# A change to a kernel

A Trainium2 kernel in raw Bass. Each change is traced through the code before it is run; then its result is given, and at the end why.

## The inputs

The reference program's inputs, by name, type and shape:

~~~text
L0_attn_hidden_states: float32 [2, 512, 512]
L0_attn_in_proj_w: float32 [18560, 512]
L0_attn_conv_w: float32 [10240, 1, 4]
L0_attn_conv_b: float32 [10240]
L0_attn_dt_bias: float32 [128]
L0_attn_A_log: float32 [128]
L0_attn_D: float32 [128]
L0_attn_norm_weight: float32 [8192]
L0_attn_out_proj_w: float32 [512, 8192]
L0_ffn_W: float32 [512, 512]
L0_ffn_b: float32 [512]
L0_ffn_A: float32 [64, 512]
L0_ffn_B: float32 [512, 64]
L0_ffn_gate_w: float32 [4, 512]
L0_ffn_gate_b: float32 [4]
~~~

## The kernel

This version passes the check below. Parts that the changes do not touch are left out, as marked.

~~~python
from contextlib import ExitStack
import numpy as np
import concourse.bass as bass
from concourse import mybir
F32 = mybir.dt.float32
F32R = mybir.dt.float32r
ALU = mybir.AluOpType
ACT = mybir.ActivationFunctionType
AXX = mybir.AxisListType.X
P = 128
NB, L, HID = 2, 512, 512
HEADS, HD, STATE, GROUPS, TAPS = 128, 64, 128, 8, 4
INTER = HEADS * HD
GN = GROUPS * STATE
KT = HID // P
NJ = L // P
NS = NJ - 1
STEPS = INTER // P
PER_GROUP = STEPS // GROUPS
EPS = 1e-5
RANKS = (8, 16, 32, 64)
MAXR = RANKS[-1]
NR = len(RANKS)
AG = MAXR + NR
UNITS = 2 * GROUPS + STEPS
# ... lines 26 to 47 left out
def mixer_kernel(nc, x, w_step, w_bc, w_dtag, w_out, par, headpar, w_ffn, w_b, b_ffn, b_gate, out):
    with ExitStack() as ctx:
# ... lines 50 to 55 left out
        ident = sb("ident", [P, P])
        causal = sb("causal", [P, P])
        ones = sb("ones", [P, 1])
# ... lines 59 to 69 left out
        ct = sb("ct", [P, GROUPS, L])
        btok = sb("btok", [P, GROUPS, NS, P])
# ... lines 72 to 83 left out
        ec_row = sb("ec_row", [P, 2, NS * P])
        mt = sb("mt", [P, 2, 2, L])
        cv = sb("cv", [P, 2, L])
        h2 = sb("h2", [P, 2, L])
        xt = sb("xt", [P, NJ, P])
        xd = sb("xd", [P, NS, P])
        S = sb("S", [P, NS, P])
        yo = sb("yo", [P, NS * P])
        tg = sb("tg", [P, L])
        sg = sb("sg", [P, 2, L])
        xg = sb("xg", [P, 2, L])
# ... lines 95 to 97 left out
        sqa = sb("sqa", [P, L])
        ms = sb("ms", [P, NJ])
# ... lines 100 to 122 left out
        seen = sb("seen", [P, NR, NJ])
        dab, dm, de = cs_row[:, 0, 0], cs_row[:, 0, 1], cs_row[:, 1, 0]
        dz, dw, dh, dden = sg[:, 0], sg[:, 1], tg[:, :], dab
        csT, dtT, ecT = xg[:, 0], xg[:, 1], tg[:, :]
        dec, dtd = yo[:, :], S[:, :, :].rearrange("p c k -> p (c k)")
        def bank(name):
# ... lines 129 to 135 stand in the diff
        ld_rawo = [sem(f"ld_rawo{i}") for i in range(2)]
        ld_cs = [sem(f"ld_cs{i}") for i in range(2)]
        ld_ec = [sem(f"ld_ec{i}") for i in range(2)]
        st_cs, st_out = sem("st_cs"), sem("st_out")
        pv, pa, pp, pe_ = sem("pro_dve"), sem("pro_act"), sem("pro_pool"), sem("pro_pe")
        a_ffn, p_ffn = sem("a_ffn"), sem("p_ffn")
        a_tap, a_th, a_tg, a_rl, a_ex, a_s1, a_xh, a_sq, a_wh, a_wn, a_woh, a_bt = (sem(n) for n in (
            "a_tap", "a_th", "a_tg", "a_rl", "a_ex", "a_s1", "a_xh", "a_sq", "a_wh", "a_wn", "a_woh", "a_bt"))
        p_wl, p_wol, p_xl, p_sqa, p_rr = (sem(n) for n in ("p_wl", "p_wol", "p_xl", "p_sqa", "p_rr"))
        v_tap, v_h2, v_x, v_xd, v_m, v_s, v_y1, v_off, v_add, v_xg, v_sg, v_g, v_ms, v_acc = (sem(n) for n in (
            "v_tap", "v_h2", "v_x", "v_xd", "v_m", "v_s", "v_y1", "v_off", "v_add", "v_xg", "v_sg", "v_g", "v_ms",
            "v_acc"))
        t_b, t_c, t_gm, t_bt, t_hs, t_g, t_t, t_st, t_d, t_off, t_out, t_ss = (sem(n) for n in (
            "t_b", "t_c", "t_gm", "t_bt", "t_hs", "t_g", "t_t", "t_st", "t_d", "t_off", "t_out", "t_ss"))
        def did(n, per=1, k=None):
            return n * per + (CR + (per if k is None else k))
        def landed(n):
            return 16 * (n // 2 + 1)
        def squares(b, m):
            return CR + (b * STEPS + m + 1) - (b * STEPS + m) // PER_GROUP - 1
# ... lines 156 to 158 left out
        def has(m):
            return 0 <= m < STEPS
# ... lines 161 to 164 left out
        def step(b, m):
            return b * LOADS + 1 + GROUPS + m
        def width(n):
            return KT * (P + AG) if n % LOADS == 0 else 2 * KT * P
        def chunk(c):
            return slice(P * c, P * (c + 1))
        block = ctx.enter_context(nc.Block())
        @block.sync
        def _(sp):
# ... lines 174 to 181 left out
            def load(n):
                r = n % LOADS
                src = w_dtag if r == 0 else w_bc[r - 1] if r <= GROUPS else w_step[r - 1 - GROUPS]
                sp.wait_ge(p_wl, did(n - 2))
                sp.dma_start(raw[:, n % 2, 0:width(n)], src).then_inc(ld_raw[n % 2], 16)
# ... lines 187 to 190 left out
            for b in range(NB):
                sp.wait_ge(t_d, did(b * STEPS - 1))
# ... lines 193 to 207 left out
                for m in range(-2, STEPS):
# ... lines 209 to 214 left out
                    if has(m + 1):
                        sp.wait_ge(a_ex, did(n - 1))
# ... lines 217 to 219 left out
                    if has(m):
                        sp.wait_ge(v_off, did(n - 2))
                        for h in range(2):
                            sp.dma_start(ec_row[HD * h:HD * (h + 1), m % 2, :],
                                         ec_dram[b, 2 * m + h:2 * m + h + 1, P:L].broadcast_to([HD, NS * P])) \
                                .then_inc(ld_ec[m % 2], 16)
            store(NB - 1)
            sp.wait_ge(st_out, NB * 16)
        @block.scalar
        def _(act):
            start(act, (a_tap, a_th, a_tg, a_rl, a_ex, a_s1, a_xh, a_sq, a_wh, a_wn, a_woh, a_bt))
            act.wait_ge(ld_const, 80)
            act.activation(nA[:, 0:1], hp[:, 1:2], ACT.Exp).then_inc(scaled, 1)
            def split_hi(n):
                act.wait_ge(ld_raw[n % 2], landed(n))
                act.activation(wh[:, n % 2, 0:width(n)], raw[:, n % 2, 0:width(n)], ACT.Copy).then_inc(a_wh, 1)
            def last_tap(un, u, src):
                act.wait_ge(v_h2, did(un - 2))
                act.activation(cv[:, u, :], src[:, :], ACT.Identity, bias=par_sb[:, un % UNITS, TAPS:TAPS + 1],
                               scale=par_sb[:, un % UNITS, TAPS - 1:TAPS]).then_inc(a_tap, 1)
            def tanh_conv(un, u, dst):
                act.wait_ge(v_tap, did(un, 3))
                act.activation(dst[:, :], cv[:, u, :], ACT.Tanh, scale=0.5).then_inc(a_th, 1)
            def rises(b, m, h):
                for j in range(NJ):
                    e = act.activation(mt[:, m % 2, h, chunk(j)], cs_row[:, m % 2, h, chunk(j)], ACT.Relu,
                                       bias=cs_tok[:, b, j, 2 * m + h:2 * m + h + 1], scale=-1.0)
                e.then_inc(a_rl, 1)
            def token_hi(b, j):
                act.wait_ge(pe_, b * PRO_PE + j + 1)
                act.activation(xTh[:, b, :, chunk(j)], bank_t[j % 2][:, :].rearrange("p (k t) -> p k t", k=KT),
                               ACT.Copy).then_inc(pa, 1)
            def split_ffn(b):
                act.wait_ge(ld_ffn, 16 * b + 16)
                act.wait_ge(t_g, did(b * STEPS - 1))
                act.activation(whf[b], raw_f, ACT.Copy).then_inc(a_ffn, 1)
            def take_b(b, g):
                act.wait_ge(t_bt, did(b * GROUPS + g))
                act.activation(btok[:, g], bo[3][:, 0:NS * P].rearrange("p (c k) -> p c k", c=NS),
                               ACT.Copy).then_inc(a_bt, 1)
            for b in range(NB):
# ... lines 261 to 268 left out
                act.activation(dab, bh[:, :], ACT.Abs, bias=hp[:, 0:1]).then_inc(pa, 1)
                act.wait_ge(pa, b * PRO_ACT + ACT_ABS)
                act.activation(de, dab, ACT.Exp, scale=-1.0).then_inc(pa, 1)
# ... lines 272 to 274 left out
                act.activation(ag[:, :, :].rearrange("p j c -> p (j c)"), bg[:, 0:NJ * AG], ACT.Copy).then_inc(pa, 1)
                split_hi(bc(b, 1))
                act.wait_ge(pv, b * PRO_DVE + PRO_DVE_SC)
                act.activation(ex[:, :, :], sc[:, :, :], ACT.Exp).then_inc(pa, 1)
                act.wait_ge(pv, b * PRO_DVE + PRO_DVE_CS)
                act.activation(ecT, csT, ACT.Exp).then_inc(pa, 1)
# ... lines 281 to 285 left out
                act.activation(uT, by[0:MAXR, :], ACT.Copy).then_inc(pa, 1)
                for g in range(GROUPS):
# ... lines 288 to 290 left out
                    last_tap(b * UNITS + 2 * g + 1, 1, bank_c[g % 2])
                    split_hi(bc(b, g + 2))
                    tanh_conv(b * UNITS + 2 * g, 0, bank_b[g % 2])
                    tanh_conv(b * UNITS + 2 * g + 1, 1, bank_c[g % 2])
                    if g >= 2:
                        take_b(b, g - 2)
                    if g == 4:
                        act.wait_ge(pe_, b * PRO_PE + PE_CS)
                        act.activation(cs_tok[:, b], bo[0][:, :].rearrange("p (j h) -> p j h", j=NJ), ACT.Copy)
                        act.activation(dt_tok[:, b], bo[1][:, :].rearrange("p (j h) -> p j h", j=NJ), ACT.Copy) \
                            .then_inc(pa, 1)
                    if g == 5:
                        act.wait_ge(pe_, b * PRO_PE + PE_TABD)
                        act.activation(dd_tok[:, b], bo[0][:, 0:NS * P].rearrange("p (j h) -> p j h", j=NS), ACT.Copy)
                        act.activation(cd_bc[:, b], bo[1][:, 0:(NS - 1) * P].rearrange("p (j h) -> p j h", j=NS - 1),
# ... lines 306 to 315 stand in the diff
                        else:
                            act.wait_ge(p_sqa, squares(b, m - 3))
                            act.activation(sq[:, :], xg[:, u, :], ACT.Square).then_inc(a_sq, 1)
                    if has(m):
# ... lines 320 to 358 stand in the diff
        @block.gpsimd
        def _(pool):
            start(pool, (p_wl, p_wol, p_xl, p_sqa, p_rr))
            pool.memset(ident[:, :], 0.0).then_inc(const_ok, 1)
            pool.memset(causal[:, :], 0.25).then_inc(const_ok, 1)
            pool.memset(ones[:, :], 1.0).then_inc(const_ok, 1)
# ... lines 365 to 367 left out
            pool.affine_select(out=ident[:, :], in_=ident[:, :], compare_op=ALU.not_equal, fill=1.0, base=0,
# ... lines 369 to 372 left out
            def scale_consts():
                pool.wait_ge(scaled, 1)
                pool.tensor_scalar(nA[:, 1:2], nA[:, 0:1], -1.0, 1.0, ALU.mult, ALU.mult).then_inc(scaled, 1)
# ... lines 376 to 379 left out
            def split_lo(n):
                pool.wait_ge(a_wh, did(n))
                for part in pieces(width(n)):
                    e = pool.tensor_tensor(wl[:, n % 2, part], raw[:, n % 2, part], wh[:, n % 2, part].bitcast(F32),
                                           ALU.subtract)
                e.then_inc(p_wl, 1)
            def rms(g):
                pool.wait_ge(v_ms, did(g))
                pool.tensor_tensor(rr[:, :], ms[:, :], minus_half[:, :], ALU.pow).then_inc(p_rr, 1)
# ... lines 389 to 391 left out
            for b in range(NB):
                if b == 0:
# ... lines 394 to 396 left out
                    split_lo(dtag(0))
# ... lines 398 to 401 left out
                if b == 0:
                    split_lo(bc(0, 0))
                pool.wait_ge(pv, b * PRO_DVE + PRO_DVE_XN)
                for j in range(NJ):
                    for part in pieces(HID):
                        e = pool.tensor_tensor(acc[:, b, j, part], acc[:, b, j, part], b_row[:, part], ALU.add)
                e.then_inc(pp, 1)
                for g in range(1, GROUPS):
# ... lines 410 to 416 stand in the diff
                        for part in pieces(L):
                            e = pool.tensor_tensor(xl[:, u, part], xg[:, u, part], xh[:, u, part].bitcast(F32),
                                                   ALU.subtract)
                        e.then_inc(p_xl, 1)
                        if (m - 2) % PER_GROUP:
                            pool.wait_ge(a_sq, did(n - 2))
                            pool.wait_ge(p_sqa, squares(b, m - 3))
# ... lines 424 to 439 stand in the diff
            start(pe, (t_b, t_c, t_gm, t_bt, t_hs, t_g, t_t, t_st, t_d, t_off, t_out, t_ss))
            pe.wait_ge(const_ok, CONST)
            def three(dst, lhs, rhs, stop=True):
                pairs = [(lhs[a], rhs[c]) for a, c in ((0, 0), (0, 1), (1, 0))]
                for n, (a, c) in enumerate(pairs):
                    for k in range(KT):
                        mm = pe.matmul(dst, a(k), c(k), start=(n == 0 and k == 0),
                                       stop=(stop and n == 2 and k == KT - 1))
                return mm
            def weights(w, u, kind):
                return lambda k: w[:, u, (kind * KT + k) * P:(kind * KT + k + 1) * P]
            def tokens(t, b, j=None):
                return lambda k: t[:, b, k, :] if j is None else t[:, b, k, chunk(j)]
            def project(dst, b, u, kind):
                return three(dst[:, :], (weights(wh, u, kind), weights(wl, u, kind)), (tokens(xTh, b), tokens(xTl, b)))
            def turn_tokens(b, j):
                pe.wait_ge(pv, b * PRO_DVE + (PRO_DVE_VAR + j + 1 if j < 2 else PRO_DVE_XN + j - 1))
                for k in range(KT):
                    mm = pe.transpose(bank_t[j % 2][:, chunk(k)], xn[:, j, chunk(k)], ident[:, :])
                mm.then_inc(pe_, 1)
# ... lines 460 to 464 left out
            def project_ag(b):
                cols = lambda k: slice(KT * P + AG * k, KT * P + AG * (k + 1))
                for j in range(NJ):
                    mm = three(bg[:, AG * j:AG * (j + 1)], (tokens(xTh, b, j), tokens(xTl, b, j)),
                               tuple((lambda k, w=w: w[:, dtag(b) % 2, cols(k)]) for w in (wh, wl)))
                mm.then_inc(pe_, 1)
            def project_ffn(b):
                pe.wait_ge(p_ffn, b + 1)
                pe.wait_ge(v_acc, did(b * GROUPS - 1, NJ))
                for j in range(NJ):
                    mm = three(bo[j][:, :], (tokens(xTh, b, j), tokens(xTl, b, j)),
                               tuple((lambda k, w=w: w[:, HID * k:HID * (k + 1)]) for w in (whf[b], wlf[b])), stop=False)
                mm.then_inc(pe_, 1)
            def scores(b, g):
# ... lines 479 to 481 left out
                pe.wait_ge(v_h2, did(b * UNITS + 2 * g + 1))
                pe.wait_ge(v_g, did(n - 1))
                for j in range(NJ):
                    mm = pe.matmul(bo[2][:, chunk(j)], h2[:, u, chunk(j)], ct[:, g, chunk(j)], start=True, stop=True)
                mm.then_inc(t_gm, 1)
                pe.wait_ge(a_bt, did(n - 1))
                for c in range(NS):
                    mm = pe.transpose(bo[3][:, chunk(c)], h2[:, u, chunk(c)], ident[:, :])
                mm.then_inc(t_bt, 1)
            for b in range(NB):
                if b == 0:
                    for j in range(NJ):
                        turn_tokens(0, j)
                    project_dt(0)
                    project_ag(0)
                for g in range(GROUPS):
                    pe.wait_ge(p_wl, did(bc(b, g)))
                    if g == 0:
                        pe.wait_ge(pa, b * PRO_ACT + ACT_ABS)
                    elif g == 1:
                        pe.wait_ge(v_off, did(b * STEPS - 1))
                        pe.wait_ge(v_ms, did(b * GROUPS - 1))
                    else:
                        pe.wait_ge(v_h2, did(b * UNITS + 2 * g - 4))
                    project(bank_b[g % 2], b, bc(b, g) % 2, 0).then_inc(t_b, 1)
                    if g == 0:
                        pe.wait_ge(pa, b * PRO_ACT + ACT_AGC)
                    elif g == 1:
                        pe.wait_ge(pa, b * PRO_ACT + ACT_UT)
                    elif g >= 2:
                        pe.wait_ge(v_h2, did(b * UNITS + 2 * g - 3))
                    project(bank_c[g % 2], b, bc(b, g) % 2, 1).then_inc(t_c, 1)
                    if g == 0:
                        project_ffn(b)
                        pe.wait_ge(pv, b * PRO_DVE + PRO_DVE_UM)
                        for j in range(NJ):
                            mm = pe.transpose(by[0:MAXR, chunk(j)], um[:, j, :], ident[:, :])
                        mm.then_inc(pe_, 1)
                    if g == 1:
                        for j in range(NJ):
                            mm = pe.matmul(bo[j][:, :], uT[:, chunk(j)], w_b_sb[:, :], start=False, stop=True)
                        mm.then_inc(pe_, 1)
                    if g == 4:
                        for dst, src in ((bo[0], csT), (bo[1], dtT)):
                            for j in range(NJ):
                                mm = pe.transpose(dst[:, chunk(j)], src[:, chunk(j)], ident[:, :])
                        mm.then_inc(pe_, 1)
                    if g == 5:
                        pe.wait_ge(pa, b * PRO_ACT + ACT_TAB)
                        for c in range(NS):
                            pe.transpose(bo[0][:, chunk(c)], dtd[:, chunk(c)], ident[:, :])
                        for c in range(1, NS):
                            mm = pe.matmul(bo[1][:, chunk(c - 1)],
                                           ecT[:, P * c + P - 1:P * c + P].broadcast_to([P, P]),
                                           ident[:, :], start=True, stop=True)
                        mm.then_inc(pe_, 1)
                    if g >= 2:
# ... lines 539 to 592 stand in the diff
                        pe.wait_ge(p_wol, did(n - 2))
                        if m == 2:
                            pe.wait_ge(a_bt, did(b * GROUPS + (GROUPS - 1)))
                            pe.wait_ge(v_g, did(b * GROUPS + (GROUPS - 1)))
                        for j in range(NJ):
                            if first and m > 2:
                                pe.wait_ge(v_acc, did((n - 2) // PER_GROUP - 1, NJ, j + 1))
                            for k, (a, c) in enumerate(((xh, woh), (xh, wol), (xl, woh))):
# ... lines 601 to 618 stand in the diff
            def tap(un, u, src, k):
                if k == 1:
                    dve.wait_ge(a_tap, did(un))
                else:
                    dve.wait_ge(v_tap, did(un, 3, k - 1))
                dve.scalar_tensor_tensor(out=cv[:, u, k:], in0=src[:, 0:L - k],
                                         scalar=par_sb[:, un % UNITS, TAPS - 1 - k:TAPS - k], in1=cv[:, u, k:],
                                         op0=ALU.mult, op1=ALU.add).then_inc(v_tap, 1)
            def silu_conv(un, u, src, dst):
# ... lines 628 to 649 stand in the diff
                done[b] += 1
                ins.then_inc(pv, 1)
            def link(b, ins):
                tick(b, ins)
                dve.wait_ge(pv, b * PRO_DVE + done[b])
            def norm_stats(b):
# ... lines 656 to 662 left out
                tick(b, dve.tensor_scalar(ve[:, :], mv[:, :, 1], EPS, None, ALU.add))
                assert done[b] == PRO_DVE_VAR
            def norm(b, j):
                dve.wait_ge(pp, b * PRO_POOL + POOL_RSTD)
                tick(b, dve.tensor_scalar(xn[:, j, :], acc[:, b, j, :], mv[:, j, 0:1], rstd[:, j:j + 1],
                                          ALU.subtract, ALU.mult))
            def token_lo(b, j):
                dve.wait_ge(pa, b * PRO_ACT + j + 1)
                tick(b, dve.tensor_tensor(xTl[:, b, :, chunk(j)],
                                          bank_t[j % 2][:, :].rearrange("p (k t) -> p k t", k=KT),
                                          xTh[:, b, :, chunk(j)].bitcast(F32), ALU.subtract))
            def soft_log(b):
                assert done[b] == PRO_DVE_XT
                dve.wait_ge(pa, b * PRO_ACT + ACT_DE)
                link(b, dve.tensor_scalar(dden, de, 2.0, None, ALU.add))
                link(b, dve.reciprocal(dden, dden))
# ... lines 679 to 685 stand in the diff
                                                     op1=ALU.mult))
                link(b, dve.scalar_tensor_tensor(out=dh, in0=dh, scalar=1.0, in1=dz, op0=ALU.add, op1=ALU.mult))
                assert done[b] == PRO_DVE_LOG
            def decays_and_route(b):
                over_r = lambda t: t.unsqueeze(2).broadcast_to([P, NJ, NR])
                dve.wait_ge(pa, b * PRO_ACT + ACT_AGC)
                link(b, dve.tensor_tensor(sc[:, :, :], ag[:, :, MAXR:AG],
                                          bg_row[:, :].unsqueeze(1).broadcast_to([P, NJ, NR]), ALU.add))
# ... lines 694 to 697 left out
                link(b, dve.scalar_tensor_tensor(out=dw, in0=dh, scalar=2.0, in1=dm, op0=ALU.mult, op1=ALU.add))
                link(b, dve.tensor_scalar(dh, dw, nA[:, 1:2], None, ALU.mult))
                dve.wait_ge(a_sq, did(b * STEPS - 1))
                dve.wait_ge(p_xl, did(b * STEPS - 1))
# ... lines 702 to 723 left out
                dve.wait_ge(t_off, did(b * STEPS - 1))
# ... lines 725 to 727 left out
            def mask_scores(b, g):
                dve.wait_ge(t_gm, did(b * GROUPS + g))
                dve.tensor_tensor(gt[:, g, :].rearrange("p (j c) -> p j c", j=NJ),
                                  bo[2][:, :].rearrange("p (j c) -> p j c", j=NJ),
                                  causal[:, :].unsqueeze(1).broadcast_to([P, NJ, P]), ALU.mult).then_inc(v_g, 1)
            for b in range(NB):
# ... lines 734 to 745 left out
                for g in range(GROUPS):
                    un = b * UNITS + 2 * g
                    for k in range(1, TAPS):
                        tap(un, 0, bank_b[g % 2], k)
                    for k in range(1, TAPS):
                        tap(un + 1, 1, bank_c[g % 2], k)
                    if g == 1:
                        dve.wait_ge(pe_, b * PRO_PE + PE_LORA)
                        dve.wait_ge(pp, b * PRO_POOL + POOL_ACC)
                        for j in range(NJ):
                            dve.tensor_tensor(acc[:, b, j, :], bo[j][:, :], acc[:, b, j, :], ALU.add).then_inc(pv, 1)
                    if g >= 2:
                        dve.wait_ge(t_bt, did(b * GROUPS + g - 2))
                    silu_conv(un, 0, bank_b[g % 2], h2[:, g % 2, :])
                    silu_conv(un + 1, 1, bank_c[g % 2], ct[:, g, :])
                    if g >= 2:
# ... lines 762 to 842 stand in the diff
def kernel(**inputs):
    import concourse.bacc as bacc
    from concourse.bass_utils import run_bass_kernel_spmd as run
    np_ = {k.split("_", 1)[1]: np.asarray(v) for k, v in inputs.items()}
    at = {k: np_[k] for k in np_}
    w = at["attn_in_proj_w"]
    ch = np.concatenate([np.arange(HD) + HD * h for h in _HEADS])
# ... lines 850 to 852 left out
    w_step = np.stack([by_d(w[INTER + ch]), by_d(w[ch])], axis=2)
    bch = np.concatenate([np.arange(STATE) + STATE * g for g in order])
    w_bc = np.stack([by_d(w[2 * INTER + bch]), by_d(w[2 * INTER + GN + bch])], axis=2)
    w_dt = by_d(w[2 * INTER + 2 * GN + np.array(_HEADS)])[0].reshape(P, -1)
# ... lines 857 to 882 left out
~~~

## The check

Each version is built for the chip and then run in the instruction-level simulator with its race detector on. The run must end, and the outputs must be finite and agree with the reference within bounds. A version can fail by a data race, a semaphore race, a deadlock, NaN or inf, wrong values, a read of memory that it has not written, or a refusal by the build. The simulator fills memory that was never written with NaN and refuses most reads of bytes that still belong to an earlier tile.

## Change 1, to the kernel above

~~~diff
--- before.py
+++ after.py
@@ -129,7 +129,7 @@
             return ctx.enter_context(nc.psum_tensor(name, [P, L], F32))
         bo = [bank(f"bo{j}") for j in range(NJ)]
         bh, bg, bt, by = bank("bh"), bank("bg"), bank("bt"), bank("by")
-        bank_b, bank_c, bank_t = (bh, bt), (bg, by), (bh, bg)
+        bank_b, bank_c, bank_t, bank_s = (bh, bt), (bg, by), (bh, bg), (bh, bt)
         ld_const, const_ok, scaled = sem("ld_const"), sem("const_ok"), sem("scaled")
         ld_x, ld_ffn = [sem(f"ld_x{i}") for i in range(NB)], sem("ld_ffn")
         ld_raw = [sem(f"ld_raw{i}") for i in range(2)]
@@ -306,10 +306,23 @@
                                        ACT.Copy).then_inc(pa, 1)
                 for m in range(-2, STEPS + 2):
                     n, un, u = b * STEPS + m, b * UNITS + 2 * GROUPS + m, m % 2
+                    mine, other = bank_s[u], bank_s[1 - u]
+                    if m == STEPS and b + 1 < NB:
+                        token_hi(b + 1, 0)
+                        token_hi(b + 1, 1)
                     if has(m - 2):
                         act.wait_ge(v_xg, did(n - 2))
                         act.wait_ge(t_out, did(n - 4))
                         act.activation(xh[:, u, :], xg[:, u, :], ACT.Copy).then_inc(a_xh, 1)
+                    if m == STEPS and b + 1 < NB:
+                        token_hi(b + 1, 2)
+                        token_hi(b + 1, 3)
+                    if has(m):
+                        act.wait_ge(t_hs, did(n))
+                        last_tap(un, u, mine)
+                        if m == 0:
+                            take_b(b, GROUPS - 2)
+                    if has(m - 2):
                         if (m - 2) % PER_GROUP == 0:
                             act.wait_ge(t_ss, did((n - 2) // PER_GROUP - 1))
                             act.activation(sqa[:, :], xg[:, u, :], ACT.Square).then_inc(a_sq, 1)
@@ -320,39 +333,26 @@
                         act.wait_ge(ld_cs[u], landed(n))
                         act.wait_ge(t_d, did(n - 2))
                         rises(b, m, 0)
-                        act.wait_ge(t_hs, did(n))
-                        last_tap(un, u, bh)
+                        act.wait_ge(t_g, did(n))
+                        act.wait_ge(v_sg, did(n - 1))
+                        act.activation(tg[:, :], bg[:, :], ACT.Tanh, scale=0.5).then_inc(a_tg, 1)
+                        tanh_conv(un, u, mine)
                         if m == 0:
-                            take_b(b, GROUPS - 2)
-                    if m == STEPS and b + 1 < NB:
-                        token_hi(b + 1, 0)
-                        token_hi(b + 1, 1)
-                    if has(m - 1):
-                        act.wait_ge(t_st, did(n - 1))
-                        act.wait_ge(t_off, did(n - 2))
-                        act.activation(S[:, 0, :], bt[:, 0:P], ACT.Copy).then_inc(a_s1, 1)
-                    if has(m):
-                        rises(b, m, 1)
-                        tanh_conv(un, u, bh)
-                        act.wait_ge(a_rl, did(n, 2))
-                        act.activation(mt[:, u], mt[:, u], ACT.Exp, scale=-1.0).then_inc(a_ex, 1)
-                    if m == STEPS and b + 1 < NB:
-                        token_hi(b + 1, 2)
-                        token_hi(b + 1, 3)
+                            take_b(b, GROUPS - 1)
                     if has(m - 1):
                         act.wait_ge(ld_rawo[1 - u], landed(n - 1))
                         act.activation(raw_o[:, 1 - u, :], raw_o[:, 1 - u, :], ACT.Identity,
                                        scale=par_sb[:, 2 * GROUPS + m - 1, 6:7]).then_inc(a_wn, 1)
-                    if has(m):
-                        act.wait_ge(t_g, did(n))
-                        act.wait_ge(v_sg, did(n - 1))
-                        act.activation(tg[:, :], bg[:, :], ACT.Tanh, scale=0.5).then_inc(a_tg, 1)
-                        if m == 0:
-                            take_b(b, GROUPS - 1)
-                    if has(m - 1):
                         act.wait_ge(a_wn, did(n - 1))
                         act.wait_ge(t_out, did(n - 3))
                         act.activation(woh[:, 1 - u, :], raw_o[:, 1 - u, :], ACT.Copy).then_inc(a_woh, 1)
+                        act.wait_ge(t_st, did(n - 1))
+                        act.wait_ge(t_off, did(n - 2))
+                        act.activation(S[:, 0, :], other[:, 0:P], ACT.Copy).then_inc(a_s1, 1)
+                    if has(m):
+                        rises(b, m, 1)
+                        act.wait_ge(a_rl, did(n, 2))
+                        act.activation(mt[:, u], mt[:, u], ACT.Exp, scale=-1.0).then_inc(a_ex, 1)
                     if has(m) and (has(m + 2) or b + 1 < NB):
                         act.wait_ge(t_g, did(n))
                         split_hi(step(b, m + 2))
@@ -410,7 +410,7 @@
                     split_lo(bc(b, g))
                 for m in range(-2, STEPS + 2):
                     n, u = b * STEPS + m, m % 2
-                    if m == STEPS - 3 and b + 1 < NB:
+                    if m == STEPS - 2 and b + 1 < NB:
                         inverse_dev(b + 1)
                     if has(m - 2):
                         pool.wait_ge(a_xh, did(n - 2))
@@ -424,16 +424,16 @@
                             for part in pieces(L):
                                 e = pool.tensor_tensor(sqa[:, part], sqa[:, part], sq[:, part], ALU.add)
                             e.then_inc(p_sqa, 1)
+                    if m >= -1 and (has(m + 1) or (m < STEPS + 1 and b + 1 < NB)):
+                        split_lo(step(b, m + 1))
                     if has(m - 1):
                         pool.wait_ge(a_woh, did(n - 1))
                         for part in pieces(HID):
                             e = pool.tensor_tensor(wol[:, 1 - u, part], raw_o[:, 1 - u, part],
                                                    woh[:, 1 - u, part].bitcast(F32), ALU.subtract)
                         e.then_inc(p_wol, 1)
-                    if m >= PER_GROUP and m < STEPS and (m - 2) % PER_GROUP == PER_GROUP - 1:
+                    if has(m) and has(m - 2) and (m - 2) % PER_GROUP == PER_GROUP - 1:
                         rms((n - 2) // PER_GROUP)
-                    if m + 2 < STEPS or (m < STEPS and b + 1 < NB):
-                        split_lo(step(b, m + 2))
                 rms(b * GROUPS + (GROUPS - 1))
         @block.tensor
         def _(pe):
@@ -539,54 +539,38 @@
                         scores(b, g - 2)
                 for m in range(STEPS + 2):
                     n, un, u = b * STEPS + m, b * UNITS + 2 * GROUPS + m, m % 2
+                    mine, other = bank_s[u], bank_s[1 - u]
+                    ends = has(m - 2) and (m - 2) % PER_GROUP == PER_GROUP - 1
+                    def sum_squares(dst):
+                        pe.wait_ge(p_sqa, squares(b, m - 2))
+                        for j in range(NJ):
+                            mm = pe.matmul(dst[:, j:j + 1], sqa[:, chunk(j)], ones[:, 0:1],
+                                           start=True, stop=True)
+                        mm.then_inc(t_ss, 1)
                     if has(m):
                         pe.wait_ge(p_wl, did(step(b, m)))
-                        pe.wait_ge(v_h2, did(un - 1 if m else un - 4))
-                        project(bh, b, step(b, m) % 2, 0).then_inc(t_hs, 1)
+                        if m < 2:
+                            pe.wait_ge(v_h2, did(un - 4 + m))
+                        project(mine, b, step(b, m) % 2, 0).then_inc(t_hs, 1)
                         if m == 0:
                             scores(b, GROUPS - 2)
-                    if m == STEPS and b + 1 < NB:
-                        pe.wait_ge(v_h2, did(un - 1))
-                        turn_tokens(b + 1, 0)
-                        pe.wait_ge(v_sg, did(n - 1))
-                        turn_tokens(b + 1, 1)
-                    if has(m - 1):
-                        g = (m - 1) % GROUPS
-                        pe.wait_ge(v_xd, did(n - 1))
-                        pe.wait_ge(v_x, did(n - 1))
-                        if m == 1:
-                            pe.wait_ge(a_bt, did(b * GROUPS + (GROUPS - 1)))
-                        for c in range(NS):
-                            mm = pe.matmul(bt[:, chunk(c)], btok[:, g, c, :], xd[:, c, :], start=True, stop=True)
-                        mm.then_inc(t_st, 1)
-                        pe.wait_ge(v_m, did(n - 1))
-                        pe.wait_ge(v_xg, did(n - 2))
-                        for j in range(NJ):
-                            for h in range(2):
-                                mm = pe.matmul(by[HD * h:HD * (h + 1), chunk(j)], xt[:, j, HD * h:HD * (h + 1)],
-                                               mt[:, 1 - u, h, chunk(j)], start=True, stop=True)
-                        mm.then_inc(t_d, 1)
-                    if has(m):
-                        pe.wait_ge(v_sg, did(n - 1))
-                        if m == 0:
                             pe.wait_ge(v_h2, did(un - 3))
+                        else:
+                            pe.wait_ge(v_sg, did(n - 1))
+                        if has(m - 2):
+                            pe.wait_ge(v_off, did(n - 2))
                         project(bg, b, step(b, m) % 2, 1).then_inc(t_g, 1)
                         if m == 0:
                             scores(b, GROUPS - 1)
-                    if m == STEPS and b + 1 < NB:
-                        turn_tokens(b + 1, 2)
-                        turn_tokens(b + 1, 3)
-                    if has(m - 1):
-                        pe.wait_ge(v_s, did(n - 1, 4))
-                        for c in range(NS):
-                            mm = pe.matmul(bt[:, chunk(c)], S[:, c, :], ct[:, g, chunk(c + 1)], start=True, stop=True)
-                        mm.then_inc(t_off, 1)
-                    if has(m - 2) and (m - 2) % PER_GROUP == PER_GROUP - 1:
-                        pe.wait_ge(p_sqa, squares(b, m - 2))
-                        for j in range(NJ):
-                            mm = pe.matmul(bt[:, NS * P + j:NS * P + j + 1], sqa[:, chunk(j)], ones[:, 0:1],
-                                           start=True, stop=True)
-                        mm.then_inc(t_ss, 1)
+                    elif b + 1 < NB:
+                        pe.wait_ge(v_off, did(n - 2))
+                        if m == STEPS:
+                            for j in range(NJ):
+                                turn_tokens(b + 1, j)
+                        else:
+                            project_ag(b + 1)
+                    if ends and m > STEPS:
+                        sum_squares(bt)
                     if has(m - 2):
                         first = (m - 2) % PER_GROUP == 0
                         pe.wait_ge(p_xl, did(n - 2))
@@ -601,18 +585,44 @@
                                 mm = pe.matmul(bo[j][:, :], a[:, u, chunk(j)], c[:, u, :], start=(first and k == 0),
                                                stop=False, skip_group_check=True)
                         mm.then_inc(t_out, 1)
+                    if ends and m < STEPS:
+                        pe.wait_ge(v_sg, did(n))
+                        sum_squares(bg)
+                    if has(m - 1):
+                        g = (m - 1) % GROUPS
+                        pe.wait_ge(v_xd, did(n - 1))
+                        pe.wait_ge(v_x, did(n - 1))
+                        if m == 1:
+                            pe.wait_ge(a_bt, did(b * GROUPS + (GROUPS - 1)))
+                        for c in range(NS):
+                            mm = pe.matmul(other[:, chunk(c)], btok[:, g, c, :], xd[:, c, :], start=True, stop=True)
+                        mm.then_inc(t_st, 1)
+                        pe.wait_ge(v_m, did(n - 1))
+                        pe.wait_ge(v_xg, did(n - 2))
+                        for j in range(NJ):
+                            for h in range(2):
+                                mm = pe.matmul(by[HD * h:HD * (h + 1), chunk(j)], xt[:, j, HD * h:HD * (h + 1)],
+                                               mt[:, 1 - u, h, chunk(j)], start=True, stop=True)
+                        mm.then_inc(t_d, 1)
                     if m == STEPS and b + 1 < NB:
                         project_dt(b + 1)
                     if has(m):
                         pe.wait_ge(v_h2, did(un))
-                        pe.wait_ge(v_off, did(n - 1))
-                        if m >= PER_GROUP and (m - 2) % PER_GROUP == PER_GROUP - 1:
+                        for j in range(NJ):
+                            mm = pe.transpose(mine[:, chunk(j)], h2[:, u, chunk(j)], ident[:, :])
+                        mm.then_inc(t_t, 1)
+                    if has(m - 1):
+                        pe.wait_ge(v_sg, did(min(n, b * STEPS + STEPS - 1)))
+                        pe.wait_ge(v_off, did(n - 2))
+                        if ends and m < STEPS:
                             pe.wait_ge(v_ms, did((n - 2) // PER_GROUP))
-                        for j in range(NJ):
-                            mm = pe.transpose(bt[:, chunk(j)], h2[:, u, chunk(j)], ident[:, :])
-                        mm.then_inc(t_t, 1)
-                if b + 1 < NB:
-                    project_ag(b + 1)
+                        for c in range(NS):
+                            if c == 0:
+                                pe.wait_ge(a_s1, did(n - 1))
+                            else:
+                                pe.wait_ge(v_s, did(n - 1, 4, 2 * c))
+                            mm = pe.matmul(bg[:, chunk(c)], S[:, c, :], ct[:, g, chunk(c + 1)], start=True, stop=True)
+                        mm.then_inc(t_off, 1)
         @block.vector
         def _(dve):
             start(dve, (v_tap, v_h2, v_x, v_xd, v_m, v_s, v_y1, v_off, v_add, v_xg, v_sg, v_g, v_ms, v_acc))
@@ -628,22 +638,21 @@
                 dve.wait_ge(a_th, did(un))
                 dve.scalar_tensor_tensor(out=dst, in0=src[:, :], scalar=1.0, in1=cv[:, u, :],
                                          op0=ALU.add, op1=ALU.mult).then_inc(v_h2, 1)
-            def mean_square(g):
+            def mean_square(g, src):
                 dve.wait_ge(t_ss, did(g))
-                dve.tensor_scalar(ms[:, :], bt[:, NS * P:NS * P + NJ], 1.0 / (INTER // GROUPS), 4 * EPS, ALU.mult, ALU.add) \
-                    .then_inc(v_ms, 1)
+                dve.tensor_scalar(ms[:, :], src[:, 0:NJ], 1.0 / (INTER // GROUPS), 4 * EPS, ALU.mult, ALU.add).then_inc(v_ms, 1)
             def add_group(b, g):
                 dve.wait_ge(p_rr, did(g))
                 dve.wait_ge(t_out, did(g * PER_GROUP + (PER_GROUP - 1)))
                 for j in range(NJ):
                     dve.scalar_tensor_tensor(out=acc[:, b, j, :], in0=bo[j][:, :], scalar=rr[:, j:j + 1],
                                              in1=acc[:, b, j, :], op0=ALU.mult, op1=ALU.add).then_inc(v_acc, 1)
-            def next_state(b, i, c):
+            def next_state(b, i, c, src):
                 for h in range(2):
                     cols = slice(HD * h, HD * (h + 1))
                     dve.scalar_tensor_tensor(out=S[:, c, cols], in0=S[:, c - 1, cols],
                                              scalar=cd_bc[:, b, c - 1, 2 * i + h:2 * i + h + 1],
-                                             in1=bt[:, P * c + HD * h:P * c + HD * (h + 1)],
+                                             in1=src[:, P * c + HD * h:P * c + HD * (h + 1)],
                                              op0=ALU.mult, op1=ALU.add).then_inc(v_s, 1)
             done = [0] * NB
             def tick(b, ins):
@@ -679,7 +688,7 @@
                 link(b, dve.tensor_tensor(dz, de, dden, ALU.mult))
                 link(b, dve.tensor_tensor(dw, dz, dz, ALU.mult))
                 if b > 0:
-                    mean_square(b * GROUPS - 1)
+                    mean_square(b * GROUPS - 1, bt)
                 link(b, dve.tensor_scalar(dh, dw, SERIES[7], None, ALU.mult))
                 for k in range(6, 0, -1):
                     link(b, dve.scalar_tensor_tensor(out=dh, in0=dh, scalar=SERIES[k], in1=dw, op0=ALU.add,
@@ -762,81 +771,80 @@
                         mask_scores(b, g - 2)
                 for m in range(STEPS + 2):
                     n, un, u = b * STEPS + m, b * UNITS + 2 * GROUPS + m, m % 2
+                    mine, other = bank_s[u], bank_s[1 - u]
                     ended = (n - 2) // PER_GROUP - 1 if m - 2 >= PER_GROUP and (m - 2) % PER_GROUP == 0 else None
                     heads = slice(2 * m - 2, 2 * m)
+                    if has(m - 2):
+                        dve.wait_ge(t_off, did(n - 2))
+                        dve.wait_ge(ld_ec[u], 2 * landed(n - 2))
+                        dve.tensor_tensor(yo[:, :], bg[:, 0:NS * P], ec_row[:, u, :], ALU.mult).then_inc(v_off, 1)
+                        dve.wait_ge(v_off, did(n - 2))
+                        dve.wait_ge(v_y1, did(n - 2))
+                        dve.tensor_tensor(by[:, P:], by[:, P:], yo[:, :], ALU.add).then_inc(v_add, 1)
+                        dve.wait_ge(v_add, did(n - 2))
+                        dve.wait_ge(p_xl, did(n - 4))
+                        dve.wait_ge(a_sq, did(n - 4))
+                        dve.tensor_tensor(xg[:, u, :], by[:, :], sg[:, u, :], ALU.mult).then_inc(v_xg, 1)
+                    if m == STEPS and b + 1 < NB:
+                        token_lo(b + 1, 0)
+                        token_lo(b + 1, 1)
                     if has(m - 1):
                         dve.wait_ge(t_t, did(n - 1))
                         dve.wait_ge(t_st, did(n - 2))
                         if m == 1:
                             dve.wait_ge(pa, b * PRO_ACT + ACT_TABD)
                         dve.tensor_tensor(xd[:, :, :].rearrange("p j (h c) -> p j h c", h=2),
-                                          bt[:, 0:NS * P].rearrange("p (j h c) -> p j h c", j=NS, h=2),
+                                          other[:, 0:NS * P].rearrange("p (j h c) -> p j h c", j=NS, h=2),
                                           dd_tok[:, b, :, heads].unsqueeze(3).broadcast_to([P, NS, 2, HD]),
                                           ALU.mult).then_inc(v_xd, 1)
                         dve.wait_ge(t_d, did(n - 2))
                         dve.tensor_tensor(xt[:, :, :].rearrange("p j (h c) -> p j h c", h=2),
-                                          bt[:, :].rearrange("p (j h c) -> p j h c", j=NJ, h=2),
+                                          other[:, :].rearrange("p (j h c) -> p j h c", j=NJ, h=2),
                                           dt_tok[:, b, :, heads].unsqueeze(3).broadcast_to([P, NJ, 2, HD]),
                                           ALU.mult).then_inc(v_x, 1)
+                    if ended is not None:
+                        add_group(b, ended)
+                    if has(m - 1):
                         dve.wait_ge(a_ex, did(n - 1))
                         dve.wait_ge(v_g, did(b * GROUPS + min(m - 1, GROUPS - 1)))
                         dve.tensor_tensor(mt[:, 1 - u], mt[:, 1 - u],
                                           gt[:, (m - 1) % GROUPS, :].unsqueeze(1).broadcast_to([P, 2, L]),
                                           ALU.mult).then_inc(v_m, 1)
-                    if ended is not None:
-                        add_group(b, ended)
+                    if m == STEPS and b + 1 < NB:
+                        token_lo(b + 1, 2)
+                        token_lo(b + 1, 3)
                     if has(m):
-                        tap(un, u, bh, 1)
+                        for k in range(1, TAPS):
+                            tap(un, u, mine, k)
+                        if m == 0:
+                            dve.wait_ge(t_bt, did(b * GROUPS + GROUPS - 2))
+                            mask_scores(b, GROUPS - 2)
+                        dve.wait_ge(a_tg, did(n))
+                        dve.scalar_tensor_tensor(out=sg[:, u, :], in0=tg[:, :], scalar=1.0, in1=bg[:, :],
+                                                 op0=ALU.add, op1=ALU.mult).then_inc(v_sg, 1)
+                        dve.wait_ge(t_t, did(n - 2))
+                        if m == 1:
+                            dve.wait_ge(t_bt, did(b * GROUPS + GROUPS - 1))
+                        silu_conv(un, u, mine, h2[:, u, :])
+                        if m == 0:
+                            mask_scores(b, GROUPS - 1)
+                        if m - 2 >= 0 and (m - 2) % PER_GROUP == PER_GROUP - 1:
+                            mean_square((n - 2) // PER_GROUP, bg)
                     if has(m - 1):
-                        if m == STEPS and b + 1 < NB:
-                            token_lo(b + 1, 0)
-                            token_lo(b + 1, 1)
                         dve.wait_ge(a_s1, did(n - 1))
-                        next_state(b, m - 1, 1)
-                    if has(m):
-                        tap(un, u, bh, 2)
-                        tap(un, u, bh, 3)
-                    if has(m - 1):
+                        next_state(b, m - 1, 1, other)
                         dve.wait_ge(v_s, did(n - 1, 4, 2))
-                        next_state(b, m - 1, 2)
+                        next_state(b, m - 1, 2, other)
                         dve.wait_ge(t_d, did(n - 1))
                         dve.scalar_tensor_tensor(out=by[:, :], in0=h2[:, 1 - u, :],
                                                  scalar=par_sb[:, 2 * GROUPS + m - 1, 5:6], in1=by[:, :],
                                                  op0=ALU.mult, op1=ALU.add).then_inc(v_y1, 1)
-                    if m == STEPS and b + 1 < NB:
-                        token_lo(b + 1, 2)
-                        token_lo(b + 1, 3)
-                    if has(m):
-                        dve.wait_ge(t_t, did(n - 2))
-                        if m < 2:
-                            dve.wait_ge(t_bt, did(b * GROUPS + GROUPS - 2 + m))
-                        if m == 0:
-                            mask_scores(b, GROUPS - 2)
-                        silu_conv(un, u, bh, h2[:, u, :])
-                        dve.wait_ge(a_tg, did(n))
-                        dve.scalar_tensor_tensor(out=sg[:, u, :], in0=tg[:, :], scalar=1.0, in1=bg[:, :],
-                                                 op0=ALU.add, op1=ALU.mult).then_inc(v_sg, 1)
-                    if has(m - 1):
-                        if m >= PER_GROUP and (m - 2) % PER_GROUP == PER_GROUP - 1:
-                            mean_square((n - 2) // PER_GROUP)
-                        dve.wait_ge(t_off, did(n - 1))
-                        dve.wait_ge(ld_ec[1 - u], 2 * landed(n - 1))
-                        dve.tensor_tensor(yo[:, :], bt[:, 0:NS * P], ec_row[:, 1 - u, :], ALU.mult).then_inc(v_off, 1)
-                        dve.wait_ge(v_off, did(n - 1))
-                        dve.wait_ge(v_y1, did(n - 1))
-                        dve.tensor_tensor(by[:, P:], by[:, P:], yo[:, :], ALU.add).then_inc(v_add, 1)
-                        dve.wait_ge(v_add, did(n - 1))
-                        dve.wait_ge(p_xl, did(n - 3))
-                        dve.wait_ge(a_sq, did(n - 3))
-                        dve.tensor_tensor(xg[:, 1 - u, :], by[:, :], sg[:, 1 - u, :], ALU.mult).then_inc(v_xg, 1)
-                    if m == 0:
-                        mask_scores(b, GROUPS - 1)
-                    if b + 1 < NB and m == STEPS - 4:
+                    if b + 1 < NB and m == STEPS - 3:
                         norm_stats(b + 1)
-                    if b + 1 < NB and STEPS - 3 <= m < STEPS - 1:
+                    if b + 1 < NB and STEPS - 2 <= m < STEPS:
                         for j in range(2):
-                            norm(b + 1, 2 * (m - (STEPS - 3)) + j)
-            mean_square(NB * GROUPS - 1)
+                            norm(b + 1, 2 * (m - (STEPS - 2)) + j)
+            mean_square(NB * GROUPS - 1, bt)
             add_group(NB - 1, NB * GROUPS - 1)
 _HEADS = [h for i in range(STEPS) for h in (16 * (i // 8) + i % 8, 16 * (i // 8) + i % 8 + 8)]
 _INS = ["x", "w_step", "w_bc", "w_dtag", "w_out", "par", "headpar", "w_ffn", "w_b", "b_ffn", "b_gate"]
~~~

### Trace

1. The diff, in order.
 - Names: adds `bank_s = (bh, bt)`.
 - ACT: `token_hi` moves around the `xh` copy. `last_tap` and `tanh_conv` use `mine`. tanh of `bg` moves earlier; `S[:,0]` comes from `other`, later, before `rises(b, m, 1)`.
 - Pool: `inverse_dev` moves to m=62. `split_lo(step(b, m + 1))` replaces `step(b, m + 2)` and precedes `wol`. The `rms` condition is reworded.
 - PE: `hs` goes into `mine`, gate into `bg`, states into `other`, transposes into `mine`, off-diagonal product into `bg`. `sum_squares` goes into `bg` or `bt`. `turn_tokens` and `project_ag` move to m=64 and 65.
 - DVE: `mean_square` and `next_state` take a source. The finish of step m-2 moves to the head of trip m. Norms shift one trip later.

2. Bank `mine`. Is it free when `project(mine, ...)` runs?
 - m=0: `bh`, PE waits `v_h2 did(un-4)`, unit 12, which is g=6 on `bank_b[0]=bh`. m=1: `bt`, `did(un-4+1)` with un=17 gives unit 14, which is g=7 on `bt`. Both are the right last readers.
 - m=10: `bh` last held step 8's states, written at trip 9 through `other`. Its readers are `S[:,0]` (`a_s1`) and `next_state` (`v_s`). Trip 9's product waits `a_s1 did(n-1)` and `v_s did(n-1, 4, 4)` at c=2, so PE has passed all readers of step 8.
 - Within a step: `last_tap` waits `t_hs`, taps wait `a_tap`, `tanh_conv` waits three `v_tap`, silu waits `a_th`, and the transposes wait `v_h2 did(un)`. `xd` and `xt` wait `t_t`, and the state matmul waits `v_xd` and `v_x`. ACT and DVE never touch the bank unordered.

3. Bank `bg` now carries gate, sums, product and tokens.
 - m=0: gate waits `v_h2 did(un-3)`, unit 13, g=6 on `bg`.
 - m=1: gate waits `v_sg(0)`; no product exists yet. The product of step 0 then waits `v_sg did(1)`.
 - m=9: gate waits `v_sg(8)` and `v_off(7)`; `sum_squares(bg)` waits `v_sg(9)`, which follows `a_tg(9)`, so both readers are finished. The product of step 8 waits `v_ms` for group 0, so the sums have been read out.
 - m=10: gate waits `v_off(8)`, the reader of that product. Closed.

4. Does the product at m=64 of batch 0 overwrite tokens in `bg`? Tokens 1 and 3 land there. First, `turn_tokens` follows `v_off did(n-2)`, step 62, so the old product is read. The printed wait makes token 3 follow `token_lo(1)` (`PRO_DVE_XN + j - 1` with j=3).
 The product's c=0 matmul waits only `a_s1(63)` before writing. On ACT that comes after `token_hi(3)`, and ScalarE is strict FIFO. For `token_lo(3)` on DVE, `a_s1` alone is insufficient.
 Between them stands `project_dt(b + 1)`. Its body is left out; it projects from the turned tokens, and at startup `project_ag`, which reads `xTl` with no wait of its own, also depends on its waiting for all `token_lo`. At startup it directly follows the four turns, so its wait must cover them. The printed lines show no fault here.
 At m=65 `project_ag` waits `v_off(63)`, the last reader of `bg`.

5. `sum_squares(bt)` at m=65: `bt` held step 63's states, drained under the waits of trip 64. The next use is g=1 of batch 1, which waits `v_ms did(b * GROUPS - 1)`. `mean_square(b * GROUPS - 1, bt)` is in `soft_log`, and the final call also names `bt`. For m=9..57 both sides name `bg`.

6. Bank `by`: before `t_d(0)` at m=1, is prologue unit 15 (`by`) read? The old PE wait was removed, but m=0's transposes wait `v_h2 did(16)`, which exceeds unit 15. Later, `t_d(m-1)` waits `v_xg(m-2)`, now at DVE's head of trip m; `y1` waits `t_d`, and the sum waits `v_y1` and `v_off`.

7. SBUF reuse.
 - `S[:,0]` waits `t_off(n-2)`, and `next_state` inherits it through `a_s1`.
 - `mt` waits `t_d(n-2)`, `tg` waits `v_sg(n-1)`, and `xg` slot u waits `p_xl(n-4)` and `a_sq(n-4)`, the step with the same slot.
 - `h2[u]` waits `t_t(n-2)`; m=0 also waits `t_bt` of g=6 and m=1 that of g=7, matching slots 0 and 1.
 - `ec_row[u]` is read for step m-2 under `2 * landed(n - 2)`, and reloaded by SP for m only after `v_off(n-2)`.
 - `sg[u]` of step m-2 is read after `t_off(n-2)`, which PE issued after `v_sg(n-1)`. That covers the read on the same engine: the Trainium skill's VectorE page warns that the drain alone does not.

8. Pool weights. m=-1 splits step 0, m=0 step 1, m=62 step 63, m=63 index 73 (the next `dtag`), m=64 index 74 (`bc(1,0)`); none is skipped or doubled. `wl` for step m+1 replaces m-1 after `a_wh`, which ACT raised after `t_g(m-1)`. SP's load of step m+2 needs `p_wl(m)`, from Pool trip m-1, and ACT splits it at the end of trip m. SP's own trip order is partly left out, but the printed waits `a_ex(n-1)` and `v_off(n-2)` are met by the head of trip m.

9. Deadlock in a middle trip, m=17. PE: hs, gate (needs `v_sg(16)`, `v_off(15)`), output of 15, sums (need `v_sg(17)`), states of 16, `t_d(16)`, transposes (need `v_h2`), product of 16. DVE: finish 15, `xd`/`xt` of 16, masks, taps, sg, silu, `mean_square`, `next_state`, `y1`. DVE's sg needs `a_tg(17)`, then silu needs `a_th(17)`; neither needs states of 16. The sums need Pool's `sqa(15)`, which needs ACT's square, placed after `last_tap`. ACT's `a_s1(16)` needs `t_st(16)`, behind the sums and before the transposes. Every edge points backward.
 At m=18 the output waits `v_acc`; `add_group` needs `p_rr`, from Pool at trip 17 after `v_ms`, and `t_out(15)`. No cycle.

10. Deadlock at m=0: PE `scores(7)` needs `v_g(6)` and `a_bt(6)`. DVE masks 6 after the taps; ACT takes b 6 right after `last_tap`. `t_g(0)` precedes `scores(7)` on PE, so sg proceeds, and mask 7 follows silu. Closed.

11. Batch edge: `norm_stats` ends DVE trip 61, `inverse_dev` starts Pool trip 62, and norms run in trips 62 and 63. Turns 0 and 1 at PE 64 need them and `v_off(62)`. `token_lo` 0 and 1 follow finish 62; ACT's `xh(62)` stands between its two token pairs and needs only `v_xg(62)` and `t_out(60)`. Turns 2 and 3 then proceed; `token_lo` 2 and 3 follow mask 63, whose `a_ex(63)` belongs to trip 63. The `pv`, `pa` and `pe_` orders are unchanged: norms, tokens, dt, ag.

12. Operands: the DVE forms take one PSUM tensor and SBUF otherwise, and the `sum_squares` groups each start and stop alone. No allocation grows.

13. No fault was found. The riskiest access is the step-63 product into `bg` over the next batch's tokens. It closes on `project_dt(b + 1)` standing before it, with `act.wait_ge(t_st, did(n - 1))` behind `token_hi(3)`. The left-out body of `project_dt` is the remaining uncertainty. The forecast is that the version passes.

Verdict before the run: it passes the check (chance of passing: 85 in 100).

### Result

The version passed the check. It also gave the right result on a Trainium2 chip.

## Why change 1 passed

A near version failed with a data race:

~~~text
PsumBankConflict: PSUM bank conflict (core 0): DVE READ(bg) and the earlier PE WRITE(bg) both use PSUM bank 5, partitions 0-31, and nothing orders them: the earlier instruction is PE instruction #899 and engine DVE is only synchronized with PE instructions through #895.
Prior Instruction I-9336 :  PE Matmult out=[dt.float32@bg_set+387:[[512, 128], [1, 1]]] in=[dt.float32@ones_set:[[1, 128], [1, 1]], dt.float32@sqa_set+384:[[512, 128], [1, 128]]] start_tensor_calc=True stop_tensor_calc=True tile_size=(128, 128) tile_position=(0, 0)  update:S[t_ss]++1
[cut]
~~~

From that version to this one (the hunks that bear on the fault; 10 others are left out):

~~~diff
--- before.py
+++ after.py
@@ -544,8 +542,8 @@
                     mine, other = bank_s[u], bank_s[1 - u]
                     ends = has(m - 2) and (m - 2) % PER_GROUP == PER_GROUP - 1
-                    def sum_squares():
+                    def sum_squares(dst):
                         pe.wait_ge(p_sqa, squares(b, m - 2))
                         for j in range(NJ):
-                            mm = pe.matmul(bg[:, NS * P + j:NS * P + j + 1], sqa[:, chunk(j)], ones[:, 0:1],
+                            mm = pe.matmul(dst[:, j:j + 1], sqa[:, chunk(j)], ones[:, 0:1],
                                            start=True, stop=True)
                         mm.then_inc(t_ss, 1)
@@ -590,4 +586,7 @@
                                                stop=False, skip_group_check=True)
                         mm.then_inc(t_out, 1)
+                    if ends and m < STEPS:
+                        pe.wait_ge(v_sg, did(n))
+                        sum_squares(bg)
                     if has(m - 1):
                         g = (m - 1) % GROUPS
@@ -616,4 +615,6 @@
                         pe.wait_ge(v_sg, did(min(n, b * STEPS + STEPS - 1)))
                         pe.wait_ge(v_off, did(n - 2))
+                        if ends and m < STEPS:
+                            pe.wait_ge(v_ms, did((n - 2) // PER_GROUP))
                         for c in range(NS):
                             if c == 0:
@@ -623,6 +624,4 @@
                             mm = pe.matmul(bg[:, chunk(c)], S[:, c, :], ct[:, g, chunk(c + 1)], start=True, stop=True)
                         mm.then_inc(t_off, 1)
-                    if ends and m < STEPS:
-                        sum_squares()
         @block.vector
         def _(dve):
@@ -781,6 +779,4 @@
                         dve.wait_ge(ld_ec[u], 2 * landed(n - 2))
                         dve.tensor_tensor(yo[:, :], bg[:, 0:NS * P], ec_row[:, u, :], ALU.mult).then_inc(v_off, 1)
-                        if ended is not None:
-                            mean_square(ended)
                         dve.wait_ge(v_off, did(n - 2))
                         dve.wait_ge(v_y1, did(n - 2))
@@ -833,4 +829,6 @@
                         if m == 0:
                             mask_scores(b, GROUPS - 1)
+                        if m - 2 >= 0 and (m - 2) % PER_GROUP == PER_GROUP - 1:
+                            mean_square((n - 2) // PER_GROUP, bg)
                     if has(m - 1):
                         dve.wait_ge(a_s1, did(n - 1))
~~~

The place most easily broken is `bg`, which carries gate, sum of squares and off-diagonal product in turn.

In the near version `sum_squares()` came after the product, writing columns 384 to 387 of `bg`. The product had already raised `t_off`, on which DVE reads `bg` into `yo`. The message fits: PE #899 is the fourth sum matmul (`bg_set+387`, updating `t_ss`) and DVE is synchronized through #895, likely the product's last matmul. Its DVE read is not named; likely it is the `yo` multiply, whose only wait on PE was `t_off`. Disjoint columns do not help: the Trainium skill's PSUM page gives the rule that two engines must not access one bank and quadrant at once, and the message reports that same bank conflict.

This version puts the sums earlier. `pe.wait_ge(v_sg, did(n))` comes before `sum_squares(bg)`, so the gate's readers are done. `mean_square` then reads on `t_ss`. `pe.wait_ge(v_ms, did((n - 2) // PER_GROUP))` stands before the product, so when `t_off` rises no sum is pending. At m = 9 this is `v_sg(9)`, sums of group 0, `v_ms` for group 0, product of step 8. The batch's last sums, at m = 65, go to `bt`.

The trace in hindsight. The forecast was right. Step 3 decided it: sums after `v_sg(9)`, product after `v_ms`, next gate after `v_off(8)`.

Step 4 has one false phrase: "waits only `a_s1(63)`". The printed code also puts `v_sg` for step 63 and `v_off` for step 62 before that matmul. Neither covers `token_lo(3)`, so its conclusion stands.

Steps 4 and 13 rest on the left-out body of `project_dt`, step 8 partly on left-out SP lines, and step 11 on unseen tick counts. The pass shows the checker found no fault on those orders. Step 13 named the token overwrite as riskiest; the near version broke instead at the sums that step 3 closes.

To carry over. When a small result is moved into a PSUM bank that another engine reads on a different semaphore, check for every write to that bank and quadrant, disjoint columns included, that the reader's wait covers it or that the write waits for the reader.
